# A change to a kernel

A Trainium2 kernel in raw Bass. Each change is traced through the code before it is run; then its result is given, and at the end why.

## The inputs

From the reference program:

~~~python
kernel_name = 'mk_gnn_resnorm_d1_gnn_r8_bcbf58'
_drawn_inputs = setup_inputs
def setup_inputs(seed: int=0):
    np.random.seed(seed)
    _w = jnp.asarray
    def _rec_inputs():
        import jax
        import jax.numpy as jnp
        _gk = jax.random.key(seed)
        x = -0.000202 + 1 * jax.random.normal(jax.random.fold_in(_gk, 1), (6250, 128), jnp.float32)
        src = jax.random.randint(jax.random.fold_in(_gk, 2), (200000,), 0, 6250, jnp.int32)
        dst = jnp.minimum((6250 * jax.random.uniform(jax.random.fold_in(_gk, 3), (200000,)) ** 2.0).astype(jnp.int32), 49999)
        _o = jnp.argsort(dst, stable=True)
        src = src[_o]
        dst = dst[_o]
        edge_attr_128 = -5.16925e-05 + 1.00005 * jax.random.normal(jax.random.fold_in(_gk, 11), (200000, 128), jnp.float32)
        return (x, src, dst, edge_attr_128)
    x, src, dst, edge_attr_128 = _rec_inputs()
    def _L0_gnn_setup():
        import jax, jax.numpy as jnp
        import numpy as np
        N = 6250
        E = 100000
        D = 128
        DE = 128
        L = 3
        key = jax.random.key(seed)
        ks = jax.random.split(key, 10)
        s = 0.05
        return dict(x=jax.random.normal(ks[0], (N, D), jnp.float32), edge_index=jax.random.randint(ks[1], (2, E), 0, N, jnp.int32), edge_attr=jax.random.normal(ks[2], (E, DE), jnp.float32), W=jax.random.normal(ks[3], (L, D, D), jnp.float32) * s, att_src=jax.random.normal(ks[4], (L, D), jnp.float32) * s, att_dst=jax.random.normal(ks[5], (L, D), jnp.float32) * s, W_e=jax.random.normal(ks[6], (L, DE, D), jnp.float32) * s, att_edge=jax.random.normal(ks[7], (L, D), jnp.float32) * s, bias=jnp.zeros((L, D), jnp.float32), ln_gamma=jnp.ones((L, D), jnp.float32), ln_beta=jnp.zeros((L, D), jnp.float32))
    _L0_gnn_all = _L0_gnn_setup()
    _L0_gnn_in = {k: v for k, v in _L0_gnn_all.items() if k in ('W', 'att_src', 'att_dst', 'W_e', 'att_edge', 'bias', 'ln_gamma', 'ln_beta')}
    del _L0_gnn_all
    return {'x': x, 'src': src, 'dst': dst, 'edge_attr_128': edge_attr_128, 'L0_gnn_W': _L0_gnn_in['W'], 'L0_gnn_att_src': _L0_gnn_in['att_src'], 'L0_gnn_att_dst': _L0_gnn_in['att_dst'], 'L0_gnn_W_e': _L0_gnn_in['W_e'], 'L0_gnn_att_edge': _L0_gnn_in['att_edge'], 'L0_gnn_bias': _L0_gnn_in['bias'], 'L0_gnn_ln_gamma': _L0_gnn_in['ln_gamma'], 'L0_gnn_ln_beta': _L0_gnn_in['ln_beta']}
def setup_inputs(seed=0):
    import zlib
    import numpy as np
    out = dict(_drawn_inputs(seed))
    spreads = {'L0_gnn_bias': (0.0, 0.1), 'L0_gnn_ln_gamma': (1.0, 0.2), 'L0_gnn_ln_beta': (0.0, 0.1)}
    factors = {'edge_attr_128': 3.713,
     'L0_gnn_att_dst': 51.869,
     'L0_gnn_W_e': 3.459,
     'L0_gnn_att_edge': 3.673}
    for name, (base, spread) in spreads.items():
        noise = np.random.default_rng([zlib.crc32(name.encode()), seed]).standard_normal(out[name].shape)
        drawn = base * np.exp(spread * noise) if base else spread * noise
        out[name] = jnp.asarray(drawn.astype(out[name].dtype))
    for name, factor in factors.items():
        out[name] = (out[name] * factor).astype(out[name].dtype)
    return out
~~~

## The kernel

This version passes the check below. Parts that the changes do not touch are left out, as marked.

~~~python
import numpy as np
import concourse.bass as bass
from concourse import mybir
from contextlib import ExitStack
FP32 = mybir.dt.float32
INT32 = mybir.dt.int32
BF16 = mybir.dt.bfloat16
ALU = mybir.AluOpType
ACT = mybir.ActivationFunctionType
AX = mybir.AxisListType
P = 128
N, E, D, L = 6250, 200000, 128, 3
NT = -(-N // P)
NCH = -(-E // P)
NVIS = NCH + NT - 1
NSB = -(-NVIS // 64)
NSB += NSB % 2
G = -(-NVIS // NSB)
G += G % 2
HG = G // 2
NV = NSB * G
PACK = 4
NWORD = -(-HG // PACK)
# ... lines 24 to 29 left out
ROW = D + 2
SLOT = C_CNT + 1
S_RF, S_RB, S_OF, S_OB, S_RD = range(5)
NFIELD = 5
EIW = P + 2 + P
KE = 8
ET = P * KE
NET = E // ET
REST = E - NET * ET
RP = REST // KE
# ... lines 40 to 42 left out
EPS_ = -(-G * P // ET)
EPAIRS = (NET - 2 * EPS_) // (2 * EPS_)
ALONG = EPAIRS * 2 * EPS_
AHEAD = 2 * EPS_
EXTRA = NET - ALONG - AHEAD
QUADS = [(t0, min(4, NT - t0)) for t0 in range(0, NT, 4)]
NQ = len(QUADS)
# ... lines 50 to 52 left out
NBK = -(-NV // P)
NVB = NBK * P
PASSES = [(0, 7), (7, NBK)]
PB = 7
X_PARTS = [(0, 4), (4, 16), (16, 32), (32, NT)]
WXW = D + 3
C_D = D + 2
class Chain:
    def __init__(self, eng, sem, base=0):
        self.eng, self.sem, self.base, self.n = eng, sem, base, 0
    def __call__(self, ins):
        self.n += 1
        ins.then_inc(self.sem, 1)
        self.eng.wait_ge(self.sem, self.base + self.n)
def build(nc, x, ei, chunk_last, edge_attr, w, wt, wet, att, params, out):
    table = nc.dram_tensor("table", (NT * P, ROW), FP32).ap()
# ... lines 69 to 74 stand in the diff
    ctx = ExitStack()
    def tensors(stack):
        def sb(name, shape, dt=FP32):
            return stack.enter_context(nc.sbuf_tensor(name, shape, dt))
        def ps(name):
            return stack.enter_context(nc.psum_tensor(name, [P, 512], FP32))
        def sem(name):
            return stack.enter_context(nc.semaphore(name))
        return sb, ps, sem
    with ctx:
        sb, ps_, sem = tensors(ctx)
# ... lines 86 to 101 left out
        par = sb("par", [P, L, 3, P])
        with ExitStack() as st:
            sb, ps_, sem = tensors(st)
# ... lines 105 to 118 left out
            pv2 = sb("pv2", [NBK, 2, P])
# ... lines 120 to 126 left out
            names = ["w_scaled", "w_means", "t_cleared", "dst_loaded", "weights_loaded", "consts_made", "tile_starts",
                     "starts_spread", "chunks_known", "rd_made", "masks_made", "masks_stored", "src_cast", "src_turned",
                     "rd_turned", "carry_found", "carry_spread", "ends_turned", "ends_made", "ends_stored", "tile_rows",
                     "tiles_turned", "row_made", "row_stored", "row_back", "att_applied", "wx_made", "scratch_done"]
            z = {n: sem("z_" + n) for n in names}
            ints_gathered = [sem("z_ints_gathered0"), sem("z_ints_gathered1")]
            x_loaded = [sem(f"z_x_loaded{i}") for i in range(len(X_PARTS))]
            nodes = sb("nodes", [P, NT, SLOT])
            hbuf = sb("hbuf", [P, NT, WXW])
            ring = sb("ring", [P, 2 * G, SLOT])
            strow = sb("strow", [G, 2, NFIELD * P], BF16)
            tirow = sb("tirow", [G, 2, L * P])
# ... lines 139 to 144 stand in the diff
            xt = sb("xt", [P, 2, 4 * P])
            dsplit = sb("dsplit", [P, NT, 3], BF16)
            drest = sb("drest", [P, 2, NT])
# ... lines 148 to 169 left out
            tcol = sb("tcol", [P, 2, L * KE])
            traw = sb("traw", [G, 2, L * P])
            arena = ring[:, G:2 * G, :].rearrange("p g c -> p (g c)")
            eit = arena[:, 0:NBK * EIW].bitcast(INT32).rearrange("p (b e) -> p b e", e=EIW)
# ... lines 174 to 186 left out
            names = ["x_turned", "x_turned_kept", "h_made", "h_kept",
                     "table_stored", "struct_used", "slots_free", "index_staged", "rd_spread", "hot_t_made",
                     "d_picked", "set_links", "dve_links", "logits_cols", "logits_rows", "prefix_max", "tails_row", "carry_row",
                     "carry_cols", "suffix_max", "heads_row", "back_row", "back_cols", "diff_made", "maxima_made",
# ... lines 191 to 206 stand in the diff
            BATCH = [(q, min(4, HG - q)) for q in range(0, HG, 4)]
            NBT = len(BATCH)
            LEAD = 4
# ... lines 210 to 212 left out
            def tile_of(eng, words, u):
                word = eng.snap(words[u // PACK], min_val=0, max_val=(1 << TBITS * PACK) - 1)
# ... lines 215 to 220 left out
            tflat = tnat.rearrange("c (a b) -> (c a) b", b=L * KE)
# ... lines 222 to 230 left out
            PRE = [(0, None)] + [(1 + k, NET - EXTRA + k) for k in range(EXTRA)] + \
                  [(item_of_tile(i), i) for i in range(AHEAD)]
            LAST_ITEM = item_of_tile(AHEAD + ALONG - 1)
            PI = item_of_tile(0) % 2
# ... lines 235 to 240 left out
            def ea_source(j, tile):
                if tile is None:
                    return (ea[0:RP, 0, :, :].rearrange("p k d -> p (k d)"),
                            edge_attr[NET * ET:E, :].rearrange("(p k) d -> p (k d)", k=KE))
                return (ea[:, j, :, :].rearrange("p k d -> p (k d)"),
                        edge_attr[bass.ds(tile * ET, ET), :].rearrange("(p k) d -> p (k d)", k=KE))
            NITEMS = LAST_ITEM + 1
            T_STORES = [(NITEMS + 1) // 2, NITEMS // 2]
# ... lines 249 to 263 stand in the diff
                        rows = struct[bass.ds(m_sb * G, G), :]
                        sp.dma_start(strow[:, h, :], rows).then_inc(struct_loaded[h], 16)
                        for f in range(2):
                            sp.dma_start(flags[:, h, f, :], perv[f:f + 1, bass.ds(m_sb * G, G)]).then_inc(struct_loaded[h], 16)
                        if with_t:
                            load_ti(m_sb, h)
                    def store_ti(m_sb, h):
                        sp.wait_ge(s["t_masked"], L * (m_sb + 1))
                        sp.dma_start(tirows[bass.ds(m_sb * G, G), :], tirow[:, h, :]).then_inc(ti_stored[h], 16)
                    def load_rd(order, m_sb, q, used):
                        if used is not None:
                            sp.wait_ge(s["hot_t_made"], used)
                            sp.wait_ge(s["rd_spread"], 16 * order)
                        sp.dma_start(rdall[:, q, :],
                                     rdrows[bass.ds(m_sb * G + q * HG, HG), :].rearrange("v e -> (v e)")
                                     .partition_broadcast(P)).then_inc(s["rd_spread"], 16)
                    def next_rd(l, m_pick, m_load, q):
                        load_rd(l * RLAYER + (m_pick + 1) * 2 + q, m_load, q, l * DLAYER + m_pick * DSB + (q + 1) * NBT + 1)
                    def store_table(l):
                        for j, (t0, n) in enumerate(QUADS):
                            sp.wait_ge(s["h_kept"], l * NQ + j + 1)
                            sp.dma_start(table[t0 * P:(t0 + n) * P, :].rearrange("(t p) f -> p t f", p=P),
                                         hbuf[:, t0:t0 + n, 0:ROW]).then_inc(s["table_stored"], 16)
                    def store_masks(p):
                        b0, b1 = PASSES[p]
                        sp.wait_ge(z["masks_made"], p + 1)
                        sp.dma_start(rdrows[b0 * P:b1 * P, :].rearrange("(b r) e -> r b e", r=P),
                                     fields[:, 0:b1 - b0, S_RD, :]).then_inc(z["masks_stored"], 16)
# ... lines 292 to 299 stand in the diff
                        sp.dma_start(wx[:, l, 0:D], w[l]).then_inc(z["weights_loaded"], 16)
                        sp.dma_start(wts[:, 0, l, :], wt[l]).then_inc(z["weights_loaded"], 16)
                        sp.dma_start(wts[:, 1, l, :], wet[l]).then_inc(z["weights_loaded"], 16)
                    sp.dma_start(gb[:, :, :].rearrange("p l c -> p (l c)"), att[:, 3 * L:5 * L])\
# ... lines 304 to 364 stand in the diff
                        load_rows(h, h, False)
                        if h == 0:
                            for q in range(2):
                                next_rd(0, NSB - 1, 0, q)
                    for h in range(2):
                        sp.wait_ge(ti_stored[h], 16 * NP2 + 1)
                    for h in range(2):
# ... lines 372 to 385 stand in the diff
                            if h == 0:
                                for q in range(2):
                                    next_rd(l, NSB - 1, 0, q)
                    sp.wait_ge(s["slots_free"], 4 + 2 * (L * NSB - 1))
                    sp.dma_start(xagain, x.rearrange("(t p) d -> p t d", p=P)).then_inc(s["x_again"], 16)
                    for j, (t0, n) in enumerate(QUADS):
                        sp.wait_ge(s["out_made"], j + 1)
                        t1 = min(t0 + n, full)
                        if t1 > t0:
                            sp.dma_start(out[t0 * P:t1 * P, :].rearrange("(t p) d -> p t d", p=P), num[:, t0:t1, :])\
                                .then_inc(s["out_stored"], 16)
# ... lines 397 to 402 stand in the diff
                        sp.wait_ge(struct_loaded[h], 48 * (L * NP2 + 1))
                        sp.wait_ge(t_stored[h], 16 * T_STORES[h])
                        sp.wait_ge(ea_loaded[h], 16 * (T_STORES[h] + 1))
# ... lines 406 to 416 stand in the diff
                            p.indirect_dma_start(ring[:, h * G + k, 0:ROW], None, table,
                                                 bass.IndirectOffsetOnAxis(ixs[:, h, k:k + 1], 0))\
                                .then_inc(gathered[h], 16)
                        if fresh_wait is not None:
                            for b in range(2):
                                pool.wait_ge(t_stored[b], 16 * fresh_wait[b])
                            pool.wait_ge(s["chunk_staged"], m_sb + 1)
                            pool.sem_inc(s["pool_paused"], 1)
                            p.indirect_dma_start(traw[:, h, :], None, tnat, bass.IndirectOffsetOnAxis(cvs[:, h:h + 1], 0))\
                                .then_inc(t_gathered[h], 16)
                    def layer_start(l):
                        pool.wait_ge(s["table_stored"], 16 * NQ * (l + 1))
                        pool.sem_inc(s["pool_paused"], 1)
# ... lines 430 to 448 left out
                    for i, (b0, b1) in enumerate(PASSES):
                        for b in range(b0, b1):
# ... lines 451 to 457 stand in the diff
                    with pool.Fori(EPAIRS + 1, NP2) as pr:
                        for h in range(2):
                            superblock(0, pr, h, T_STORES)
                    with pool.Fori(1, L) as l:
                        layer_start(l)
                        with pool.Fori(0, NP2) as pr:
                            for h in range(2):
                                superblock(l, pr, h, None)
                    pool.wait_ge(s["x_again"], 16)
                    pool.sem_inc(s["pool_paused"], 1)
# ... lines 468 to 471 left out
                def _(pe):
                    t = nc.tensor
                    words = [pe.alloc_register(f"word{k}") for k in range(NWORD)]
                    def pause():
                        pe.sem_inc(s["pe_paused"], 1)
                    def t_product(c, par, p=P):
                        pe.wait_ge(s["ea_kept"], c + 1)
                        pe.wait_ge(s["t_kept"], c)
# ... lines 480 to 483 left out
                    def turn_group(c, jpar, gi, p=P, p_before=P):
# ... lines 485 to 489 left out
                        last.then_inc(s["ea_turned"], 1)
                        if not isinstance(c, int) or c >= 1:
                            t_product(c - 1, 1 - gi, p_before)
                    def turn_item(j, jpar, loads):
                        pe.wait_ge(ea_loaded[jpar], 16 * loads)
                        rest, after_rest = (isinstance(j, int) and j == k for k in range(2))
# ... lines 496 to 530 left out
                    def pick(B, bi, taken=None):
                        b0, n = BATCH[bi]
# ... lines 533 to 540 left out
                    def superblock(l, pr, h, edges, picks=True):
                        g = l * NSB + 2 * pr + h
                        nxt = (2 * pr + h + 1) * 2 * NWORD
                        pe.wait_ge(s["logits_cols"], g + 1)
                        if edges:
                            pe.wait_ge(s["ea_kept"], 2 * (J0 + (2 * pr + h) * EPS_))
# ... lines 547 to 570 left out
                        pe.sem_inc(s["struct_used"], 1)
# ... lines 572 to 577 left out
                        with pe.Fori(0, 2) as q:
                            for bi, (b0, n) in enumerate(BATCH):
# ... lines 580 to 593 left out
                                if edges:
                                    j = J0 + (2 * pr + h) * EPS_ + q * (EPS_ // 2) + bi // 2
                                    jp = (J0 + bi // 2) % 2
# ... lines 597 to 603 left out
                    pe.sem_inc(s["d_picked"], 1)
# ... lines 605 to 679 left out
                def _(act):
                    a = nc.scalar
                    def keep_turned(c, cpar, p=P):
                        act.wait_ge(s["ea_turned"], c + 1)
                        if not isinstance(c, int) or c >= 2:
# ... lines 685 to 687 left out
                    def keep_t(c, jpar, gi, stores, p=P):
                        act.wait_ge(s["t_made"], c + 1)
                        if gi == 0:
                            act.wait_ge(t_stored[jpar], 16 * stores)
# ... lines 692 to 698 stand in the diff
                        keep_turned(c, 0, p)
# ... lines 700 to 705 stand in the diff
                        for k in range(t0, t0 + n):
                            a.activation(hbuf[:, k, 0:D], hbuf[:, k, 0:D], ACT.Copy, scale=sm[:, 9, k:k + 1])\
                                .then_inc(s["self_scaled"], 1)
                    def self_weights(l):
# ... lines 710 to 712 left out
                        act.sem_inc(s["act_paused"], 1)
# ... lines 714 to 719 left out
                    def transform(l):
# ... lines 721 to 723 left out
                        for j, (t0, n) in enumerate(QUADS):
# ... lines 725 to 729 left out
                            act.sem_inc(s["act_paused"], 1)
# ... lines 731 to 736 left out
                    def superblock(l, pr, h, edges):
                        g = l * NSB + 2 * pr + h
                        act.wait_ge(s["diff_made"], g + 1)
                        a.activation(wrow[:, :], diff[:, :], ACT.Exp).then_inc(s["w_rows"], 1)
                        act.wait_ge(s["carry_drop"], g + 1)
                        a.activation(drop[:, 1:2], drop[:, 0:1], ACT.Exp).then_inc(s["carry_factor"], 1)
                        act.wait_ge(s["weights_ready"], g + 1)
                        act.sem_inc(s["act_paused"], 1)
                        with act.Fori(0, 2) as q:
                            def weigh(bi):
                                b0, n = BATCH[bi]
                                for u in range(b0, b0 + n):
                                    slot = ring[:, bass.ds(h * G + q * HG + u, 1), 0:D + 1]
                                    a.activation(slot, slot, ACT.Copy, scale=wcol[:, h, bass.ds(q * HG + u, 1)])\
                                        .then_inc(s["weighted"], 1)
                            weigh(0)
                            for bi in range(NBT):
                                if bi + 1 < NBT:
                                    weigh(bi + 1)
                                if edges:
                                    base = (2 * pr + h) * EPS_ + q * (EPS_ // 2)
                                    half = (2 * pr + h) * (EPS_ // 2) + q * (EPS_ // 4) + (J0 + bi // 2) // 2
                                    j = J0 + base + bi // 2
                                    jp = (J0 + bi // 2) % 2
                                    c = 2 * j + bi % 2
                                    keep_turned(c, bi % 2)
# ... lines 763 to 768 stand in the diff
                            .then_inc(x_loaded[i], 16)
                    act.wait_ge(z["consts_made"], 9)
                    whole = NCH // P * P
# ... lines 772 to 788 stand in the diff
                    with act.Fori(1, L) as l:
                        transform(l)
                        with act.Fori(0, NP2) as pr:
                            for h in range(2):
                                superblock(l, pr, h, False)
                    self_weights(L)
                    for j in range(NQ + 4):
# ... lines 796 to 799 left out
                        if 3 <= j <= NQ + 2:
                            t0, n = QUADS[j - 3]
                            act.wait_ge(s["v_var"], j - 2)
                            a.activation(sm[:, 2, t0:t0 + n], sm[:, 1, t0:t0 + n], ACT.Sqrt).then_inc(s["v_std"], 1)
                        if 4 <= j:
                            t0, n = QUADS[j - 4]
                            act.wait_ge(s["v_scales"], j - 3)
# ... lines 807 to 809 left out
                            last.then_inc(s["out_made"], 1)
                @block.vector
                def _(dve):
# ... lines 813 to 829 left out
                    def mean_and_spread(l, j):
                        t0, n = QUADS[j]
                        dve.wait_ge(s["stats_made"], (l - 1) * NQ + j + 1)
                        dve.sem_inc(s["dve_paused"], 1)
# ... lines 834 to 845 left out
                    def keep_h(l, j):
                        t0, n = QUADS[j]
                        if isinstance(l, int):
                            dve.wait_ge(s["h_made"], j + 1)
                            for k in range(0, n, 2):
                                m = min(2, n - k)
                                pair = banks[2 + 2 * (j % 3) + k // 2][:, 0:m * WXW].rearrange("p (t c) -> p t c", c=WXW)
                                last = v.tensor_tensor(hbuf[:, t0 + k:t0 + k + m, :], pair,
                                                       shift[:, 0:1, :].broadcast_to([P, m, WXW]), ALU.add)
                        else:
                            dve.wait_ge(s["std_turned"], (l - 1) * NQ + j + 1)
                            dve.wait_ge(s["h_made"], l * NQ + j + 1)
                            dve.sem_inc(s["dve_paused"], 1)
# ... lines 859 to 863 left out
                    def turn_hot(B, bi, q, order):
                        b0, n = BATCH[bi]
                        if bi == 0:
                            dve.wait_ge(s["rd_spread"], 16 * (order + 1))
# ... lines 868 to 875 left out
                    def stage_index(m_sb, h):
                        v.tensor_copy(ixs[:, h, :], idx[:, bass.ds(m_sb * G, G)]).then_inc(s["index_staged"], 1)
                    def stage_chunk(m_sb, h):
                        v.tensor_copy(cvs[:, h:h + 1], cvi[:, bass.ds(m_sb, 1)]).then_inc(s["chunk_staged"], 1)
                    def layer_start(l):
# ... lines 881 to 895 left out
                        dve.sem_inc(s["dve_paused"], 1)
# ... lines 897 to 906 left out
                        dve.sem_inc(s["dve_paused"], 1)
                        v.memset(nodes[:, :, :], 0.0).then_inc(s["nodes_cleared"], 1)
                        dve.wait_ge(s["nodes_cleared"], l + 1)
                        dve.sem_inc(s["dve_paused"], 1)
                        if isinstance(l, int):
                            dve.wait_ge(z["row_back"], 16)
                            dve.sem_inc(s["dve_paused"], 1)
# ... lines 914 to 917 left out
                    def superblock(l, pr, h, fresh, picks=True):
                        g = l * NSB + 2 * pr + h
                        pair = l * NP2 + pr + 1
# ... lines 921 to 924 left out
                        dve.wait_ge(struct_loaded[h], 48 * pair)
                        if fresh:
                            v.tensor_scalar(outside[:, :], field[S_RD], 0.0, -BIG, ALU.is_lt, ALU.mult)\
# ... lines 928 to 934 stand in the diff
                        if fresh:
                            dve.wait_ge(t_gathered[h], 16 * pair)
# ... lines 937 to 945 left out
                        else:
                            dve.wait_ge(ti_loaded[h], 16 * (pair - NP2))
# ... lines 948 to 990 left out
                        dve.sem_inc(s["dve_paused"], 1)
                        with dve.Fori(0, 2) as q:
# ... lines 993 to 1021 left out
                            dve.sem_inc(s["slots_free"], 1)
# ... lines 1023 to 1045 left out
                    def last_stage():
                        gamma = par[:, L - 1, 1, :]
                        for j in range(NQ + 4):
# ... lines 1049 to 1058 left out
                            if 3 <= j <= NQ + 2:
                                t0, n = QUADS[j - 3]
                                dve.wait_ge(s["v_spread"], j - 2)
                                v.tensor_scalar(sm[:, 1, t0:t0 + n], mv[:, t0:t0 + n, 1], LN_EPS, None, ALU.add)\
                                    .then_inc(s["v_var"], 1)
                            if j >= 4:
                                t0, n = QUADS[j - 4]
                                dve.wait_ge(s["v_std"], j - 3)
                                v.reciprocal(sm[:, 3, t0:t0 + n], sm[:, 2, t0:t0 + n]).then_inc(s["v_std_turned"], 1)
# ... lines 1068 to 1077 left out
                            if j >= 4:
                                t0, n = QUADS[j - 4]
                                dve.wait_ge(s["v_std_turned"], j - 3)
                                v.scalar_tensor_tensor(sm[:, 4, t0:t0 + n], mv[:, t0:t0 + n, 0], -1.0, sm[:, 3, t0:t0 + n],
                                                       ALU.mult, ALU.mult).then_inc(s["v_scales"], 1)
                            if j < NQ:
                                mean_and_spread(L, j)
                            if 2 <= j <= NQ + 1:
# ... lines 1086 to 1089 left out
                                last.then_inc(s["v_stats"], 1)
                                dve.wait_ge(s["v_stats"], j - 1)
                                for k in range(n):
                                    last = v.bn_aggr(mv[:, t0 + k, :], stats[:, 1, k, :])
                                last.then_inc(s["v_spread"], 1)
                    dve.sem_inc(s["slots_free"], 2)
                    dve.sem_inc(s["acc_done"], 2)
                    for n in ("hot_t_made", "d_taken"):
                        dve.sem_inc(s[n], 1)
                    v.memset(ring[:, 0:G, C_CNT], 1.0)
                    v.memset(brow[:, :, G:G + 1], -BIG)
                    v.memset(shift[:, 0, D:WXW], 0.0).then_inc(s["base_set"], 1)
                    dve.wait_ge(s["base_set"], 1)
# ... lines 1103 to 1119 left out
                    v.tensor_copy(shift[:, 0, 0:D], par[:, 0, 0, :]).then_inc(z["wx_made"], 1)
# ... lines 1121 to 1136 left out
                    def cast_sources(i):
                        b0, b1 = PASSES[i]
                        dve.wait_ge(ints_gathered[i], 16 * (b1 - b0))
                        v.tensor_copy(tmp[:, 0:b1 - b0, :], eit[:, b0:b1, P + 2:EIW]).then_inc(z["src_cast"], 1)
                    def keep_columns(i, to, first, turned):
                        b0, b1 = PASSES[i]
                        dve.wait_ge(turned, i + 1)
                        for b in range(b0, b1, 4):
                            c = min(4, b1 - b) * P
                            last = v.tensor_copy(to[:, b * P:b * P + c], banks[first + (b - b0) // 4][:, 0:c])
                        return last
                    def masks(i):
                        b0, b1 = PASSES[i]
                        nb = b1 - b0
                        dst = eit[:, b0:b1, 1:P + 1]
# ... lines 1152 to 1158 stand in the diff
                        link(v.scalar_tensor_tensor(low, rel, 1.0, ok, ALU.add, ALU.mult))
                        v.tensor_scalar(rel, low, -1.0, None, ALU.add).then_inc(z["rd_made"], 1)
                        link(v.tensor_scalar(fields[:, 0:nb, S_RD, :], low, -1.0, None, ALU.add))
                        for n, off in ((S_RF, 0), (S_RB, 2)):
                            link(v.tensor_tensor(low, dst, eit[:, b0:b1, off:off + P], ALU.not_equal))
# ... lines 1164 to 1190 left out
                    for k in range(1, PACK):
                        some = len(range(k, HG, PACK))
# ... lines 1193 to 1210 left out
                    v.tensor_copy(pv2[:, :, :], banks[0][0:NBK, 0:2 * P].rearrange("b (f e) -> b f e", f=2))\
                        .then_inc(z["ends_made"], 1)
                    dve.wait_ge(z["w_means"], 1)
                    for l in range(1, L):
                        v.tensor_tensor(wx[:, l, :], wg[:, l - 1, :], banks[1][:, (l - 1) * WXW:l * WXW], ALU.subtract)
                        sums = banks[3][:, (l - 1) * WXW:l * WXW]
# ... lines 1217 to 1223 stand in the diff
                    with dve.Fori(0, NP2 - 1) as pr:
                        for h in range(2):
                            superblock(0, pr, h, True)
                    for h in range(2):
                        superblock(0, NP2 - 1, h, True, h == 0)
                    layer_end(0)
                    with dve.Fori(1, L) as l:
                        layer_start(l)
                        with dve.Fori(0, NP2 - 1) as pr:
# ... lines 1233 to 1238 left out
def kernel(x, src, dst, edge_attr_128, L0_gnn_W, L0_gnn_att_src, L0_gnn_att_dst, L0_gnn_W_e,
# ... lines 1240 to 1262 left out
    par = np.stack([np.asarray(L0_gnn_bias), np.asarray(L0_gnn_ln_gamma), np.asarray(L0_gnn_ln_beta)], 1).reshape(-1)
# ... lines 1264 to 1276 left out
~~~

## The check

Each version is built for the chip and then run in the instruction-level simulator with its race detector on. The run must end, and the outputs must be finite and agree with the reference within bounds. A version can fail by a data race, a semaphore race, a deadlock, NaN or inf, wrong values, a read of memory that it has not written, or a refusal by the build. The simulator fills memory that was never written with NaN and refuses most reads of bytes that still belong to an earlier tile.

## Change 1, to the kernel above

~~~diff
--- before.py
+++ after.py
@@ -69,6 +69,7 @@
     tnat = nc.dram_tensor("tnat", (NCH, L * P), FP32).ap()
     struct = nc.dram_tensor("struct", (NVB, NFIELD * P), BF16).ap()
     rdrows = nc.dram_tensor("rdrows", (NVB, P), BF16).ap()
+    vsrc = nc.dram_tensor("vsrc", (NVB, P), INT32).ap()
     tirows = nc.dram_tensor("tirows", (NV, L * P), FP32).ap()
     perv = nc.dram_tensor("perv", (2, NVB), FP32).ap()
     packed = nc.dram_tensor("packed", (1, NSB * 2 * NWORD), INT32).ap()
@@ -139,6 +140,7 @@
             flags = sb("flags", [1, 2, 2, G])
             ixs = sb("ixs", [P, 2, G], INT32)
             cvs = sb("cvs", [G, 2], INT32)
+            spix = sb("spix", [1, 2, P], INT32)
             rdall = sb("rdall", [P, 2, HG * P], BF16)
             hot_t = sb("hot_t", [P, 2, 4 * P], BF16)
             hot = sb("hot", [P, 8, P])
@@ -191,16 +193,17 @@
                      "carry_drop", "w_rows", "carry_factor", "w_cols", "factor_spread", "weights_ready", "weighted",
                      "hot_made", "summed", "acc_done", "f_made", "f_exp", "self_scaled", "u_made", "stats_made", "spread_found",
                      "var_made", "std_made", "std_turned", "nodes_cleared", "x_beta", "centred", "v_made",
-                     "v_stats", "v_spread", "v_var", "v_std", "v_std_turned", "v_scales", "out_made", "out_stored", "x_again", "base_set",
+                     "v_stats", "v_spread", "v_var", "v_std", "v_std_turned", "v_scales", "out_made", "out_stored", "x_again", "base_set", "spix_loaded",
                      "ea_turned", "ea_kept", "t_made", "t_kept", "t_masked",
                      "chunk_staged", "d_taken", "fcol_made", "outside_made", "act_paused",
-                     "pool_paused", "pe_paused", "dve_paused"]
+                     "pool_paused", "pe_paused", "dve_paused", "sp_paused"]
             s = {n: sem("l_" + n) for n in names}
             struct_loaded = [sem("l_struct_loaded0"), sem("l_struct_loaded1")]
             ti_loaded = [sem("l_ti_loaded0"), sem("l_ti_loaded1")]
             ti_stored = [sem("l_ti_stored0"), sem("l_ti_stored1")]
             t_gathered = [sem("l_t_gathered0"), sem("l_t_gathered1")]
             gathered = [sem("l_gathered0"), sem("l_gathered1")]
+            rows_fetched = [[sem(f"l_rows_fetched{h}{i}") for i in range(2)] for h in range(2)]
             ea_loaded = [sem("l_ea_loaded0"), sem("l_ea_loaded1")]
             t_stored = [sem("l_t_stored0"), sem("l_t_stored1")]
             NP2 = NSB // 2
@@ -249,15 +252,23 @@
             with nc.Block() as block:
                 @block.sync
                 def _(sp):
-                    def load_ea(j, par, tile):
-                        dst, src = ea_source(par, tile)
-                        sp.dma_start(dst, src).then_inc(ea_loaded[par], 16)
-                    def store_t(j, par, tile):
-                        sp.wait_ge(s["t_kept"], 2 * j + 2)
-                        if tile is None:
-                            sp.dma_start(tflat[NET * P:NET * P + RP, :], tcol[0:RP, par, :]).then_inc(t_stored[par], 16)
-                        else:
-                            sp.dma_start(tflat[bass.ds(tile * P, P), :], tcol[:, par, :]).then_inc(t_stored[par], 16)
+                    fetch = [sp.alloc_register(f"row{k}") for k in range(16)]
+                    def load_sources(order, m_sb, h):
+                        sp.wait_ge(s["spix_loaded"], 16 * order + 1)
+                        sp.sem_inc(s["sp_paused"], 1)
+                        sp.dma_start(spix[:, h, :], vsrc[bass.ds(m_sb * G + G - 1, 1), :]).then_inc(s["spix_loaded"], 16)
+                    def fetch_rows(g, order, h):
+                        sp.wait_ge(s["slots_free"], 2 * g + 2)
+                        sp.sem_inc(s["sp_paused"], 1)
+                        sp.wait_ge(s["spix_loaded"], 16 * order + 17)
+                        sp.sem_inc(s["sp_paused"], 1)
+                        for r0 in range(0, P, 8):
+                            some = fetch[r0 % 16:r0 % 16 + 8]
+                            sp.load(some, spix[0:1, h, r0:r0 + 8])
+                            for k in range(8):
+                                row = sp.snap(some[k], min_val=0, max_val=N - 1)
+                                sp.dma_start(ring[r0 + k:r0 + k + 1, h * G + G - 1, 0:ROW], table[bass.ds(row, 1), :])\
+                                    .then_inc(rows_fetched[h][k % 2], 16)
                     def load_ti(m_sb, h):
                         sp.dma_start(tirow[:, h, :], tirows[bass.ds(m_sb * G, G), :]).then_inc(ti_loaded[h], 16)
                     def load_rows(m_sb, h, with_t):
@@ -292,8 +303,13 @@
                         sp.dma_start(struct[b0 * P:b1 * P, :].rearrange("(b r) f -> r b f", r=P),
                                      fields[:, 0:b1 - b0, :, :].rearrange("p b f e -> p b (f e)"))\
                             .then_inc(z["masks_stored"], 16)
+                        sp.dma_start(vsrc[b0 * P:b1 * P, :].rearrange("(b r) e -> r b e", r=P),
+                                     eit[:, b0:b1, P + 2:EIW]).then_inc(z["masks_stored"], 16)
                     for h in range(2):
                         sp.sem_inc(ti_stored[h], 1)
+                        for i in range(2):
+                            sp.sem_inc(rows_fetched[h][i], 1)
+                    sp.sem_inc(s["spix_loaded"], 1)
                     sp.dma_start(cl, chunk_last.partition_broadcast(P)).then_inc(z["dst_loaded"], 16)
                     sp.dma_start(attc[:, :], att[:, 0:3 * L]).then_inc(z["weights_loaded"], 16)
                     for l in range(L):
@@ -304,61 +320,41 @@
                         .then_inc(z["weights_loaded"], 16)
                     sp.dma_start(par[:, :, :, :].rearrange("p l c d -> p (l c d)"),
                                  params.partition_broadcast(P)).then_inc(z["weights_loaded"], 16)
-                    load_ea(0, 0, PRE[0][1])
-                    load_ea(1, 1, PRE[1][1])
                     store_table(0)
                     sp.wait_ge(z["row_made"], 1)
                     sp.dma_start(packed[0, :].rearrange("(s w) -> s w", w=2 * NWORD),
                                  pvi[:, :, :].rearrange("s q w -> s (q w)")).then_inc(z["row_stored"], 16)
                     sp.wait_ge(z["row_stored"], 16)
                     sp.dma_start(ntile[:, :], packed).then_inc(z["row_back"], 16)
-                    sp.wait_ge(z["t_cleared"], 32)
-                    for k, (j, tile) in enumerate(PRE):
-                        sp.wait_ge(s["ea_turned"], 2 * j + 2)
-                        nxt = PRE[k + 2][1] if k + 2 < len(PRE) else AHEAD + k + 2 - len(PRE)
-                        load_ea(j + 2, j % 2, nxt)
-                        if k:
-                            store_t(j - 1, (j - 1) % 2, PRE[k - 1][1])
-                        if k == EXTRA + 1:
-                            store_masks(0)
-                        if k == EXTRA + 1 + AHEAD // 2:
-                            store_masks(1)
-                            sp.wait_ge(z["ends_made"], 1)
-                            for f in range(2):
-                                sp.dma_start(perv[f, :].rearrange("(b r) -> b r", r=P), pv2[:, f, :])\
-                                    .then_inc(z["ends_stored"], 16)
-                            sp.wait_ge(z["ends_stored"], 32)
-                            sp.wait_ge(z["masks_stored"], 64)
-                            load_rows(0, 0, False)
-                            load_rows(1, 1, False)
-                            load_rd(0, 0, 0, None)
-                            sp.wait_ge(s["rd_spread"], 16)
-                            load_rd(1, 0, 1, None)
+                    store_masks(0)
+                    store_masks(1)
+                    sp.wait_ge(z["ends_made"], 1)
+                    for f in range(2):
+                        sp.dma_start(perv[f, :].rearrange("(b r) -> b r", r=P), pv2[:, f, :])\
+                            .then_inc(z["ends_stored"], 16)
+                    sp.wait_ge(z["ends_stored"], 32)
+                    sp.wait_ge(z["masks_stored"], 96)
+                    load_rows(0, 0, False)
+                    load_rows(1, 1, False)
+                    load_rd(0, 0, 0, None)
+                    sp.wait_ge(s["rd_spread"], 16)
+                    load_rd(1, 0, 1, None)
                     for q in range(2):
                         next_rd(0, 0, 1, q)
-                    with sp.Fori(0, EPAIRS) as pr:
+                    def superblock(l, pr, h):
+                        m_sb = 2 * pr + h
+                        order = l * NSB + m_sb
+                        if isinstance(l, int):
+                            store_ti(m_sb, h)
+                        sp.wait_ge(s["struct_used"], l * NSB + m_sb + 1)
+                        load_rows(m_sb + 2, h, not isinstance(l, int))
+                        load_sources(order, m_sb + 2, h)
+                        for q in range(2):
+                            next_rd(l, m_sb + 1, m_sb + 2, q)
+                        fetch_rows(l * NSB + m_sb + 2, order, h)
+                    with sp.Fori(0, NP2 - 1) as pr:
                         for h in range(2):
-                            g = 2 * pr + h
-                            store_ti(g, h)
-                            sp.wait_ge(s["struct_used"], g + 1)
-                            load_rows(g + 2, h, False)
-                            for k in range(EPS_):
-                                tile = AHEAD + g * EPS_ + k
-                                j, side = tile + EXTRA + 1, (PI + h * EPS_ + k) % 2
-                                sp.wait_ge(s["ea_turned"], 2 * j + 2)
-                                load_ea(j + 2, side, tile + 2)
-                                store_t(j - 1, 1 - side, tile - 1)
-                                if k == EPS_ // 2 - 1:
-                                    next_rd(0, g + 1, g + 2, 0)
-                            next_rd(0, g + 1, g + 2, 1)
-                    store_t(LAST_ITEM, LAST_ITEM % 2, AHEAD + ALONG - 1)
-                    with sp.Fori(EPAIRS, NP2 - 1) as pr:
-                        for h in range(2):
-                            store_ti(2 * pr + h, h)
-                            sp.wait_ge(s["struct_used"], 2 * pr + h + 1)
-                            load_rows(2 * pr + h + 2, h, False)
-                            for q in range(2):
-                                next_rd(0, 2 * pr + h + 1, 2 * pr + h + 2, q)
+                            superblock(0, pr, h)
                     for h in range(2):
                         store_ti(NSB - 2 + h, h)
                         sp.wait_ge(s["struct_used"], NSB - 2 + h + 1)
@@ -372,14 +368,16 @@
                         load_ti(h, h)
                     with sp.Fori(1, L) as l:
                         store_table(l)
+                        for h in range(2):
+                            load_sources(l * NSB - 2 + h, h, h)
+                        sp.wait_ge(s["table_stored"], 16 * NQ * (l + 1))
+                        fetch_rows(l * NSB, l * NSB - 2, 0)
                         for q in range(2):
                             next_rd(l, 0, 1, q)
+                        fetch_rows(l * NSB + 1, l * NSB - 1, 1)
                         with sp.Fori(0, NP2 - 1) as pr:
                             for h in range(2):
-                                sp.wait_ge(s["struct_used"], l * NSB + 2 * pr + h + 1)
-                                load_rows(2 * pr + h + 2, h, True)
-                                for q in range(2):
-                                    next_rd(l, 2 * pr + h + 1, 2 * pr + h + 2, q)
+                                superblock(l, pr, h)
                         for h in range(2):
                             sp.wait_ge(s["struct_used"], l * NSB + NSB - 2 + h + 1)
                             load_rows(h, h, True)
@@ -397,6 +395,7 @@
                         if t1 < t0 + n:
                             sp.dma_start(out[full * P:N, :], nodes[0:out_rows, full, 0:D]).then_inc(s["out_stored"], 16)
                     sp.wait_ge(s["out_stored"], 16 * (-(-full // 4) + 1))
+                    sp.wait_ge(s["spix_loaded"], 16 * (L * NSB - 2) + 1)
                     sp.wait_ge(s["rd_spread"], 16 * (L * RLAYER + 2))
                     for h in range(2):
                         sp.wait_ge(ti_loaded[h], 16 * ((L - 1) * NP2 + 1))
@@ -406,11 +405,11 @@
                 @block.gpsimd
                 def _(pool):
                     p = nc.gpsimd
-                    def superblock(l, pr, h, fresh_wait):
+                    def superblock(l, pr, h, fresh_wait, slots=G - 1):
                         m_sb = 2 * pr + h
                         g = l * NSB + m_sb
                         pool.wait_ge(s["index_staged"], g + 1)
-                        for k in range(G):
+                        for k in range(slots):
                             if k % HG == 0:
                                 pool.wait_ge(s["slots_free"], 2 * g + 1 + k // HG)
                                 pool.sem_inc(s["pool_paused"], 1)
@@ -451,7 +450,10 @@
                             p.indirect_dma_start(eit[:, b, :], None, ei, bass.IndirectOffsetOnAxis(cvb[:, b:b + 1], 0))\
                                 .then_inc(ints_gathered[i], 16)
                     layer_start(0)
-                    with pool.Fori(0, EPAIRS + 1) as pr:
+                    for h in range(2):
+                        items = (h + 1) * (EPS_ // 2)
+                        superblock(0, 0, h, [items + (EXTRA + 2) // 2, items + (EXTRA + 1) // 2], G)
+                    with pool.Fori(1, EPAIRS + 1) as pr:
                         for h in range(2):
                             items = (pr * 2 + h + 1) * (EPS_ // 2)
                             superblock(0, pr, h, [items + (EXTRA + 2) // 2, items + (EXTRA + 1) // 2])
@@ -692,7 +694,16 @@
                         place = tcol[0:p, jpar, :].rearrange("p (l k) -> p k l", l=L)[:, gi * SUB:(gi + 1) * SUB, :]
                         a.activation(place, banks[5][0:p, 0:SUB * L].rearrange("p (k l) -> p k l", l=L), ACT.Copy)\
                             .then_inc(s["t_kept"], 1)
-                    def item(j, jpar, half):
+                    def load_ea(par, tile):
+                        dst, src = ea_source(par, tile)
+                        act.dma_start(dst, src).then_inc(ea_loaded[par], 16)
+                    def store_t(j, par, tile):
+                        act.wait_ge(s["t_kept"], 2 * j + 2)
+                        if tile is None:
+                            act.dma_start(tflat[NET * P:NET * P + RP, :], tcol[0:RP, par, :]).then_inc(t_stored[par], 16)
+                        else:
+                            act.dma_start(tflat[bass.ds(tile * P, P), :], tcol[:, par, :]).then_inc(t_stored[par], 16)
+                    def item(j, jpar, half, nxt, before):
                         c = 2 * j
                         rest, after_rest = (isinstance(j, int) and j == k for k in range(2))
                         p = RP if rest else P
@@ -700,6 +711,9 @@
                         if not rest:
                             keep_t(c - 1, 1 - jpar, 1, None, RP if after_rest else P)
                         keep_turned(c + 1, 1, p)
+                        load_ea(jpar, nxt)
+                        if not rest:
+                            store_t(j - 1, 1 - jpar, before)
                         keep_t(c, jpar, 0, half, p)
                     def scale_self(j):
                         t0, n = QUADS[j]
@@ -763,6 +777,8 @@
                                     if bi % 2 == 0:
                                         keep_t(c - 1, 1 - jp, 1, None)
                                     else:
+                                        load_ea(jp, j - EXTRA + 1)
+                                        store_t(j - 1, 1 - jp, j - EXTRA - 2)
                                         keep_t(c - 1, jp, 0, half)
                     for i, (t0, t1) in enumerate(X_PARTS):
                         act.dma_start(num[:, t0:t1, :], x[t0 * P:t1 * P, :].rearrange("(t p) d -> p t d", p=P))\
@@ -772,17 +788,23 @@
                     act.dma_start(tnat[0:whole, :].rearrange("(c p) f -> p c f", p=P),
                                   zeros[:, :].unsqueeze(1).broadcast_to([P, NCH // P, L * P])).then_inc(z["t_cleared"], 16)
                     act.dma_start(tnat[whole:NCH, :], zeros[0:NCH - whole, :]).then_inc(z["t_cleared"], 16)
+                    load_ea(0, PRE[0][1])
+                    load_ea(1, PRE[1][1])
+                    act.wait_ge(z["t_cleared"], 32)
                     transform(0)
                     for j in range(EXTRA + 1):
-                        item(j, j % 2, j // 2)
-                    with act.Fori(0, AHEAD // 2) as i:
+                        item(j, j % 2, j // 2, PRE[j + 2][1], PRE[j - 1][1] if j else None)
+                    item(EXTRA + 1, (EXTRA + 1) % 2, (EXTRA + 1) // 2, 2, PRE[EXTRA][1])
+                    item(EXTRA + 2, (EXTRA + 2) % 2, (EXTRA + 2) // 2, 3, 0)
+                    with act.Fori(1, AHEAD // 2) as i:
                         for k in range(2):
                             j = item_of_tile(0) + k
-                            item(j + 2 * i, j % 2, j // 2 + i)
+                            item(j + 2 * i, j % 2, j // 2 + i, 2 * i + k + 2, 2 * i + k - 1)
                     with act.Fori(0, EPAIRS) as pr:
                         for h in range(2):
                             superblock(0, pr, h, True)
                     keep_t(2 * LAST_ITEM + 1, LAST_ITEM % 2, 1, None)
+                    store_t(LAST_ITEM, LAST_ITEM % 2, AHEAD + ALONG - 1)
                     with act.Fori(EPAIRS, NP2) as pr:
                         for h in range(2):
                             superblock(0, pr, h, False)
@@ -928,7 +950,9 @@
                                 .then_inc(s["outside_made"], 1)
                             dve.wait_ge(s["outside_made"], g + 1)
                         dve.wait_ge(s["d_taken"], l * 2 * NSB + (2 * pr + h + 1) * 2 + 1)
-                        dve.wait_ge(gathered[h], 16 * G * pair)
+                        dve.wait_ge(gathered[h], 16 * ((G - 1) * pair + 1))
+                        for i in range(2):
+                            dve.wait_ge(rows_fetched[h][i], 8 * P * (pair - 1) + 1)
                         stage_index(2 * pr + h + 2, h)
                         v.tensor_tensor(scol[:, :], ring[:, h * G:(h + 1) * G, C_S], dedge[:, h, :], ALU.add)\
                             .then_inc(s["logits_cols"], 1)
@@ -1152,7 +1176,7 @@
                         ok, low, rel = valid[:, 0:nb, :], tmp[:, 0:nb, :], rdf[:, 0:nb, :]
                         dve.wait_ge(z["src_turned"], i + 1)
                         if i:
-                            dve.wait_ge(z["masks_stored"], 32)
+                            dve.wait_ge(z["masks_stored"], 48)
                         link(v.tensor_tensor(rel, dst, n128[:, b0:b1].unsqueeze(2).broadcast_to([P, nb, P]), ALU.subtract))
                         link(v.tensor_scalar(low, rel, 0.0, None, ALU.is_ge))
                         link(v.scalar_tensor_tensor(ok, rel, float(P), low, ALU.is_lt, ALU.mult))
@@ -1217,7 +1241,7 @@
                         v.tensor_tensor(shift[:, l, 0:D], sums[:, 0:D], par[:, l, 0, :], ALU.add)
                         link(v.tensor_copy(shift[:, l, D:WXW], sums[:, D:WXW]))
                     link(v.memset(shift[:, 1:L, C_ONE:C_ONE + 1], 1.0))
-                    dve.wait_ge(z["masks_stored"], 64)
+                    dve.wait_ge(z["masks_stored"], 96)
                     link(v.memset(ring[:, G:2 * G, C_CNT], 1.0))
                     dve.sem_inc(s["slots_free"], 2)
                     layer_start(0)
~~~

### Trace

1. Hunks in order.
 - New DRAM `vsrc` (NVB,P) INT32; new SBUF `spix` [1,2,P] INT32.
 - Semaphores `spix_loaded`, `sp_paused` and four `rows_fetched[h][i]`.
 - Sync: `load_ea` and `store_t` leave; `load_sources` and `fetch_rows` arrive; `store_masks` also writes `vsrc`; initial increments; setup loses the PRE loop; one `superblock` serves all layers; layer start gains fetches; one final wait.
 - Pool: `slots=G-1`, with pair 0 peeled at G slots.
 - Scalar: `load_ea` and `store_t` inside `item`, `superblock` and the tail; the first two loads and the `t_cleared` wait.
 - Vector: the `gathered` threshold, `rows_fetched` waits, `masks_stored` 48 and 96.

2. Constants. NT=49, NCH=1563, NVIS=1611, NSB=26, G=62, HG=31, NV=1612, NBK=13, NP2=13, NET=195, EPS_=8, EPAIRS=11, AHEAD=16, EXTRA=3, RP=40, NQ=13. By the old code's `j = tile + EXTRA + 1`, item = tile + 4, so LAST_ITEM=195, NITEMS=196, T_STORES=[98,98].

3. `vsrc` contents. `eit[:, b, P+2:EIW]` is the field that `cast_sources` copies to `tmp` for the turned index. Row `b*P+r` holds visit v's 128 sources; the gather reads `idx[:, m_sb*G+k]` with one source per partition. `load_sources` reads `vsrc[m_sb*G+G-1]` into `spix`, and `fetch_rows` sends the `table` row that element r names to ring partition r, slot G-1. Same rows, INT32 on both sides. The lines that turn `tmp` into `idx` are left out. The largest v is 25*62+61=1611, below 1664.

4. Is `vsrc` stored from live bytes? `sp.wait_ge(z["masks_made"], p + 1)` follows Vector's `ints_gathered` wait. `eit` lies in ring half 1; before the `C_CNT` memset and the second `sem_inc(slots_free, 2)` Vector waits `masks_stored` 96. Stores per pass are rdrows, struct, vsrc = 48, two passes = 96. Pass 1's wait of 48 cannot be met by pass 1 stores, because those follow `masks_made` 2, which follows the wait. Sync waits 96 before any load. Closed.

5. `spix_loaded` count. Initial 1. Layer 0: m_sb 0..23, orders 0..23. Layer 1 start: `l*NSB-2+h` = 24, 25; the loop gives 26..49; layer 2 start 50, 51, then 52..75. Total 76, and the final wait is 16*76+1. Order 25 waits 16*25+1, so order 24 has landed in full before order 25 is in flight; partial increments of 16 are never mistaken. Middle trip m=10: order 10 waits 161, fetch waits 177. Closed.

6. `rows_fetched`. One fetch issues 128 DMAs, k%2 giving 64 to each semaphore: 64*16=1024=8*P. Vector waits `8*P*(pair-1)+1`. Pair 1 needs the initial 1 (rows by Pool, G slots). Pair 2 needs one fetch, from sync `superblock` 0/1. Layer 1's first pair is 14 and needs 13: 12 in layer 0 plus one at the layer start. The last pair 39 needs 38 = 12+13+13. Is the total shared by two generations? The next fetch for h waits `slots_free` past the consumer, so no. Fetch completion order does not matter, since the full count is awaited.

7. `gathered`. Pair 1: 62 gathers, 16*(61+1). Pair 2: 123, 16*(122+1). Later +61 each, equal to the wait. With slots=61, k=0 and k=31 still hit `k % HG == 0`. Closed for the printed wait.

8. Slot reuse. `slots_free` starts at 4 after both increments; after superblock m it is 2m+6. `fetch_rows(m+2)` waits 2(m+2)+2=2m+6, exactly the end of m, the threshold Pool used for this slot. Columns 0:ROW only, so `C_CNT` survives. At layer 1: `fetch_rows(26)` waits 54 = 4+2*25; `fetch_rows(27)` waits 56 = all 26 done.

9. Table order. In layer 0 the first fetch follows superblock 0, whose gathers followed Pool's `table_stored` wait. Later layers wait `table_stored` explicitly. The next `store_table` waits `h_kept`, behind Vector's `rows_fetched` waits. Closed.

10. Does sync now deadlock, blocking at the end of m? Superblock m needs struct m (sync m-2), rd for m+1 (sync m-1), rows m (sync m-2). All are issued earlier. `next_rd(l, m+1, m+2, q)` waits the picks for m+1, made during superblock m (only the final superblock is traced with picks False), and it stands before the fetch. `store_ti(m+1)` is delayed until m ends, but only a later reuse of `tirow[h]` and sync's own `ti_stored` wait before `load_ti`, after all the stores, need it. At a layer start, `fetch_rows(l*NSB)` precedes the `next_rd(l,0,1,q)` waits and none of its waits needs them; the second fetch needs only the previous layer. No cycle.

11. Moved tile loads. Item j: `keep_turned(c+1)` waits `ea_turned` >= 2j+2, the removed sync wait, so `ea[:, jpar]` is free. `store_t(j-1)` waits `t_kept` 2j, reached by the just-issued `keep_t(2j-1)`; Scalar waits on its own completed work. Next tiles: j=0..3 give 193,194,0,1; j=4 gives 2; j=5 gives 3; i=1 gives 4,5 with before 1,2; i=7,k=1 gives 17, before 14. j=1 stores the rest item (None) from parity 0. All equal the old values.

12. Main loop. Item j has tile j-4, next `j-EXTRA+1`=j-2, before `j-EXTRA-2`=j-5. Odd bi: `keep_turned(2j+1)` waits 2j+2; the preceding even bi did `keep_t(2j-1)`. The last item 195 loads tile 193, in range. Loads 198, 99 per parity, equal to `T_STORES[h] + 1`. The final `store_t` has t_kept 392 and tile 191. J0 is not printed, but the former `half` and `c` arithmetic and item 20 agree.

13. Can Scalar's later stores starve Pool? Superblock g needs items to 8g+11; during superblock g-1 Scalar stores up to 18+8g. For g=0 items through 18 are stored before it, against 11 needed. `keep_t` at gi=0 waits stores issued one item earlier. `act.wait_ge(z["t_cleared"], 32)` replaces sync's wait before writes into `tnat`. Closed.

14. Setup order. Masks, ends and rd loads no longer follow turned items. They still wait `masks_made`, `ends_made`, `ends_stored`, `masks_stored`; Vector and PE do not wait on sync for tile loads any more. Whether a left-out scratch view shares `rdall` cannot be told.

15. Register reads. `sp.load` follows the `spix_loaded` wait; groups of 8 alternate over 16 registers and each is snapped before use. Reloading `spix[h]` comes a whole fetch later on the same sequencer. The single-row DMA is [1,130] to [1,130], with no cast or transpose, so legal on this queue by the Trainium skill's DMA engines page. The range `max_val=N-1` needs padded sources below 6250; v=1611 may be padding, and the host code for it is left out. `spix` adds 1 KiB per partition; the total cannot be formed.

16. Weighing. No fault follows from printed lines. The riskiest access is the set of 128 row DMAs into ring slot G-1; `sp.wait_ge(s["slots_free"], 2 * g + 2)` guards the write and Vector's `8 * P * (pair - 1) + 1` wait guards the read. Remaining doubt lies in the padding value, register handling and space. The forecast is a pass.

Verdict before the run: it passes the check (chance of passing: 77 in 100).

### Result

The version passed the check. It also gave the right result on a Trainium2 chip.

## Why change 1 passed

A near version failed with a data race:

~~~text
RaceCondition: Single-core race (core 0)
WRITE(ring) without proper synchronization with prior op WRITE(ring) that updates l_rows_fetched00 to 11281, but this WRITE only waited on l_rows_fetched00 >= 11265. Both are SDMA packets (numbered per (queue, engine) ring, over the whole run, in the order their producers registered them): prior is packets on HWDGE queue of SP (qSPDynamicHW) engines 0 (#3023 on engine 0); current is packets on SWDGE queue 0 (qPoolDynamic) engines 0,1,2,3,4,5,6,7,8,9,10,11,12,13,14,15 (#1564 on engine 0): different DMA queues, and nothing but a waited semaphore orders packets across queues. Remedy: wait the ear [cut]
[cut]
~~~

From that version to this one (the hunks that bear on the fault; 2 others are left out):

~~~diff
--- before.py
+++ after.py
@@ -403,9 +406,9 @@
                 def _(pool):
                     p = nc.gpsimd
-                    def superblock(l, pr, h, fresh_wait):
+                    def superblock(l, pr, h, fresh_wait, slots=G - 1):
                         m_sb = 2 * pr + h
                         g = l * NSB + m_sb
                         pool.wait_ge(s["index_staged"], g + 1)
-                        for k in range(G if isinstance(l, int) and isinstance(pr, int) else G - 1):
+                        for k in range(slots):
                             if k % HG == 0:
                                 pool.wait_ge(s["slots_free"], 2 * g + 1 + k // HG)
@@ -450,5 +453,5 @@
                     for h in range(2):
                         items = (h + 1) * (EPS_ // 2)
-                        superblock(0, 0, h, [items + (EXTRA + 2) // 2, items + (EXTRA + 1) // 2])
+                        superblock(0, 0, h, [items + (EXTRA + 2) // 2, items + (EXTRA + 1) // 2], G)
                     with pool.Fori(1, EPAIRS + 1) as pr:
                         for h in range(2):
~~~

For every superblock after the first pair, slot `G - 1` of each ring half must have one writer: sync's `fetch_rows`. `slots=G - 1` as a default argument, with `G` passed only in the peeled `superblock(0, 0, h, ..., G)`, keeps Pool out. Pool's 61 gathers per trip then match Vector's `16 * ((G - 1) * pair + 1)`.

The near version chose the count by `isinstance(l, int) and isinstance(pr, int)`. Its race pairs an SP write that raises `l_rows_fetched00` to 11281 with a Pool write to `ring` ordered only after 11265. Since 11265 = 1024*11 + 1, eleven fetches are complete, and 11281 is the first row DMA of the twelfth, which belongs to pair 13, `pr` = 12. With EPAIRS = 11 and NP2 = 13, `pool.Fori(EPAIRS + 1, NP2)` has exactly one trip. Likely a one-trip loop hands the body a plain int, so the test chose G and Pool also gathered slot 61; the message does not print the index type.

The rule comes from the message, and the Trainium skill's DMA page agrees: only a waited semaphore orders DMAs on different queues. `slots_free` orders both writers after the old reader, but neither after the other. Two other hunks of the near diff are left out here; the message names only the two writes to `ring`, and no run shown tests the printed hunks alone.

The trace in hindsight. The forecast was right. Step 7 decided it: it counted 62 gathers for pair 1 and 61 for each later pair, which leaves slot 61 to sync, and steps 6 and 8 closed that writer with `8 * P * (pair - 1) + 1` and `slots_free`. The trace did not note that `pool.Fori(EPAIRS + 1, NP2)` has one trip, which the explicit argument makes harmless. Steps 3, 12, 14 and 15 rested partly on left-out lines: how `idx` is made, J0, scratch sharing with `rdall`, and padded sources and space. The pass settles these for this input and build: space fits and row indices stay usable. The chip result was right too.

To carry over. When a DMA write of one buffer slot moves to another queue for only some trips, count the old queue's writes per trip with the trip count of each loop, and select the peeled case by an explicit argument rather than by the Python type of a loop index.
